# A change to a kernel

A Trainium2 kernel in Tile for eight cores. Each change is traced through the code before it is run; then its result is given, and at the end why.

## The inputs

From the reference program:

~~~python
kernel_name = 'mk_metaformer_d1_conv_nhwc256_r4_10b186'
~~~

The reference program's inputs, by name, type and shape, before any split over the cores:

~~~text
x: bfloat16 [32, 16, 16, 64]
L0_conv_w_q: bfloat16 [1, 1, 64, 256]
L0_conv_w_k: bfloat16 [1, 1, 64, 256]
L0_conv_w_v: bfloat16 [1, 1, 64, 256]
L0_conv_w_local: bfloat16 [3, 3, 256, 256]
L0_conv_b_local: bfloat16 [256]
L0_conv_w_out: bfloat16 [1, 1, 256, 64]
L0_conv_b_out: bfloat16 [64]
L0_ffn_Wg: bfloat16 [64, 8]
L0_ffn_bg: bfloat16 [8]
L0_ffn_W1: bfloat16 [8, 64, 256]
L0_ffn_b1: bfloat16 [8, 256]
L0_ffn_W2: bfloat16 [8, 256, 64]
L0_ffn_b2: bfloat16 [8, 64]
~~~

## The kernel

This version passes the check below. Lines that stand in the diff are not repeated here, as marked.

~~~python
from concourse import mybir
from concourse.libnrt import (
    PhysicalAddress,
    get_dma_mask_from_physical,
    logical_to_physical_core_id,
)
F32, BF, FH = mybir.dt.float32, mybir.dt.bfloat16, mybir.dt.float16
AF, ALU, AX = mybir.ActivationFunctionType, mybir.AluOpType, mybir.AxisListType
PHYS = lambda k, node=0: logical_to_physical_core_id(k, node, trn_type="TRN2")
def input_shard_spec():
    return {"x": (("core_a", "core_b", "hbm"), None, None, None)}
def send_to_root(tc, cc, sem, recv, slot_of, src, first):
    total = sum(
        bin(get_dma_mask_from_physical(PHYS(r), PHYS(0))).count("1") for r in range(1, 8)
    )
    for arm in tc.SwitchCoreId([mybir.EngineType.Pool], n=512):
        r = arm.logical % 8
        if r == 0:
            if first:
                cc.wait_entry_barrier(synchronizes=[recv])
            cc.wait_inc(sem, total, acquire=[recv])
            continue
        root = PHYS(arm.logical - r, arm.node_id_4)
        pa = PhysicalAddress.from_phys(root, node_id=arm.node_id_4)
        cc.remote_dma(
            slot_of(r), src, remote_sem=sem, pid=pa.pnc, routing_id=pa.rid,
            dma_engine_mask=get_dma_mask_from_physical(arm.pa.phys, root),
        )
def kernel(tc, ins, outs):
    nc = tc.nc
    V, S, G, T = nc.vector, nc.scalar, nc.gpsimd, nc.tensor
    flat = lambda a: a.rearrange("b h w c -> (b h w) c")
    xv = flat(ins["x"][:, :, :, :]).rearrange("(h p t) c -> h p t c", h=2, t=4)
    ov = flat(outs[0][:, :, :, :]).rearrange("(r h p t) c -> h p r (t c)", r=8, h=2, t=4)
    from contextlib import ExitStack
    with ExitStack() as es:
        cp = es.enter_context(tc.tile_pool(name="const", bufs=1))
# ... lines 38 to 254 stand in the diff
            pc = med([64, 512])
            for grp in range(2):
                for dc in range(3):
                    T.matmul(out=pc[:].rearrange("c (b r w) -> c b r w", b=2, r=16), lhsT=wc[:, grp, dc],
                             rhs=xpad[:, 2 * h:2 * h + 2, grp:grp + 16, dc:dc + 16],
                             start=grp == 0 and dc == 0, stop=grp == 1 and dc == 2)
# ... lines 261 to 290 stand in the diff
            lg = sm.tile([128, 4, 8], F32, name="lg")
            V.tensor_copy(lg[:], pg[:])
            top = sm.tile([128, 4, 8], F32, name="top")
            for t in range(4):
                V.max(out=top[:, t], in_=lg[:, t])
            d = sm.tile([128, 4], F32, name="d")
# ... lines 297 to 360 stand in the diff
~~~

## The check

Each version is built for the chip and then run in the instruction-level simulator with its race detector on. The run must end, and the outputs must be finite and agree with the reference within bounds. A version can fail by a data race, a semaphore race, a deadlock, NaN or inf, wrong values, a read of memory that it has not written, or a refusal by the build. The simulator fills memory that was never written with NaN and refuses most reads of bytes that still belong to an earlier tile. Tile gives a tile its slot at its first write; tiles of one tag take their slots in the order in which the code first writes them, while other ready work may be reordered; a deadlock over slots is found when the kernel is built.

## Change 1, to the kernel above

~~~diff
--- before.py
+++ after.py
@@ -38,217 +38,211 @@
         wk = es.enter_context(tc.tile_pool(name="work", bufs=2))
         sm = es.enter_context(tc.tile_pool(name="small", bufs=4))
         pb = es.enter_context(tc.psum_pool(name="pbig", bufs=2))
-        pm = es.enter_context(tc.psum_pool(name="pmed", bufs=4))
+        pm = es.enter_context(tc.psum_pool(name="pmed", bufs=3))
+        pc_ = es.enter_context(tc.psum_pool(name="pacc", bufs=1))
         med = lambda shape, dt=F32: pm.tile(shape, dt, name="med", tag="med")
         big = lambda: pb.tile([128, 2, 512], F32, name="big", tag="big")
+        idb = cp.tile([128, 160], BF, name="idb")
+        G.memset(idb[:], 1.0)
+        G.affine_select(out=idb[:], in_=idb[:], pattern=[[-1, 160]], compare_op=ALU.is_equal,
+                        fill=0.0, base=0, channel_multiplier=1)
+        mhalf = cp.tile([128, 4], F32, name="mhalf")
+        G.memset(mhalf[:], -0.5)
         x = [cp.tile([128, 4, 64], BF, name=f"x{h}") for h in range(2)]
-        for h in range(2):
-            nc.sync.dma_start(out=x[h][:], in_=xv[h])
+        nc.sync.dma_start(out=x[0][:], in_=xv[0])
+        nc.scalar.dma_start(out=x[1][:], in_=xv[1])
         wq = cp.tile([64, 256], BF, name="wq")
         wk_ = cp.tile([128, 256], BF, name="wk_")
         wv = cp.tile([64, 256], BF, name="wv")
         sq = lambda k: ins[k][:, :, :, :].rearrange("a b i o -> (a b i) o")
-        nc.scalar.dma_start(out=wv[:], in_=sq("L0_conv_w_v"))
-        nc.scalar.dma_start(out=wq[:], in_=sq("L0_conv_w_q"))
+        nc.sync.dma_start(out=wq[:], in_=sq("L0_conv_w_q"))
         nc.scalar.dma_start(out=wk_[64:128, :], in_=sq("L0_conv_w_k"))
+        nc.sync.dma_start(out=wv[:], in_=sq("L0_conv_w_v"))
         wl = cp.tile([128, 2, 9, 256], BF, name="wl")
         wlv = ins["L0_conv_w_local"][:, :, :, :].rearrange("a b (k i) o -> k i (a b) o", k=2)
         for k in range(2):
             nc.sync.dma_start(out=wl[:, k], in_=wlv[k])
         wo = cp.tile([128, 2, 64], BF, name="wo")
-        nc.gpsimd.dma_start(out=wo[:], in_=sq("L0_conv_w_out").rearrange("(g p) o -> p g o", p=128))
+        G.dma_start(out=wo[:], in_=sq("L0_conv_w_out").rearrange("(g p) o -> p g o", p=128))
         bl = cp.tile([128, 2], BF, name="bl")
-        nc.gpsimd.dma_start(out=bl[:], in_=ins["L0_conv_b_local"][:].rearrange("(g p) -> p g", p=128), allow_slow_non_contiguous=True)
-        bo = cp.tile([1, 64], BF, name="bo")
-        nc.gpsimd.dma_start(out=bo[:], in_=ins["L0_conv_b_out"][:].rearrange("(o c) -> o c", o=1))
+        G.dma_start(out=bl[:], in_=ins["L0_conv_b_local"][:].rearrange("(g p) -> p g", p=128), allow_slow_non_contiguous=True)
         w1 = cp.tile([65, 8, 256], BF, name="w1")
         nc.sync.dma_start(out=w1[0:64], in_=ins["L0_ffn_W1"][:, :, :].rearrange("e d h -> d e h"))
-        nc.gpsimd.dma_start(out=w1[64:65], in_=ins["L0_ffn_b1"][:, :].rearrange("(o e) h -> o e h", o=1))
         w2 = cp.tile([128, 8, 2, 64], BF, name="w2")
         nc.sync.dma_start(out=w2[:], in_=ins["L0_ffn_W2"][:, :, :].rearrange("e (k p) d -> p (e k) d", p=128))
+        bo = cp.tile([1, 64], BF, name="bo")
         wg = cp.tile([65, 8], BF, name="wg")
-        nc.gpsimd.dma_start(out=wg[0:64], in_=ins["L0_ffn_Wg"][:, :])
-        nc.gpsimd.dma_start(out=wg[64:65], in_=ins["L0_ffn_bg"][:].rearrange("(o e) -> o e", o=1))
         b2r = cp.tile([32, 64], BF, name="b2r")
+        nc.sync.dma_start(out=wg[0:64], in_=ins["L0_ffn_Wg"][:, :])
+        nc.sync.dma_start(out=w1[64:65], in_=ins["L0_ffn_b1"][:, :].rearrange("(o e) h -> o e h", o=1))
+        nc.sync.dma_start(out=wg[64:65], in_=ins["L0_ffn_bg"][:].rearrange("(o e) -> o e", o=1))
+        nc.sync.dma_start(out=bo[:], in_=ins["L0_conv_b_out"][:].rearrange("(o c) -> o c", o=1))
         for t in range(4):
-            nc.gpsimd.dma_start(out=b2r[8 * t:8 * t + 8], in_=ins["L0_ffn_b2"][:, :])
-        idb = cp.tile([128, 128], BF, name="idb")
-        G.memset(idb[:], 1.0)
-        G.affine_select(out=idb[:], in_=idb[:], pattern=[[-1, 128]], compare_op=ALU.is_equal,
-                        fill=0.0, base=0, channel_multiplier=1)
-        idh = cp.tile([128, 128], FH, name="idh")
-        V.tensor_copy(idh[:], idb[:])
+            nc.sync.dma_start(out=b2r[8 * t:8 * t + 8], in_=ins["L0_ffn_b2"][:, :])
         ones = cp.tile([128, 128], FH, name="ones")
         V.memset(ones[:], 1.0)
-        mgw = cp.tile([128, 8], F32, name="mgw")
-        V.tensor_reduce(out=mgw[:], in_=idb[:].rearrange("p (b k) -> p k b", k=8), axis=AX.X, op=ALU.add)
-        sel1 = cp.tile([128, 1], F32, name="sel1")
-        V.memset(sel1[:], 0.0)
-        selp = cp.tile([128, 4, 1], F32, name="selp")
-        for c in range(4):
-            V.tensor_reduce(out=selp[:, c], in_=idb[:, 40 * c:40 * c + 8], axis=AX.X, op=ALU.add)
-        V.tensor_reduce(out=sel1[:], in_=selp[:].rearrange("p c o -> p (c o)"), axis=AX.X, op=ALU.add)
-        sel = cp.tile([128, 64], BF, name="sel")
-        V.tensor_copy(sel[:], sel1[:].broadcast_to([128, 64]))
+        vs = [cp.tile([128, 4, 8, 33], FH, name=f"vs{h}") for h in range(2)]
+        for h in range(2):
+            V.memset(vs[h][:, :, :, 32:33], 1.0)
+        idh = cp.tile([128, 128], FH, name="idh")
+        V.tensor_copy(idh[:], idb[:, 0:128])
+        selc = cp.tile([128, 8], F32, name="selc")
+        V.tensor_reduce(out=selc[:], in_=idb[:].rearrange("p (c k) -> p k c", k=40)[:, 0:8], axis=AX.X, op=ALU.add)
+        selk = cp.tile([128, 8, 64], BF, name="selk")
+        V.tensor_copy(selk[:], selc[:].unsqueeze(2).broadcast_to([128, 8, 64]))
         xpad = cp.tile([128, 4, 18, 18], FH, name="xpad")
-        G.memset(xpad[:], 0.0)
         recv = [cp.tile([128, 7, 256], BF, name=f"recv{h}") for h in range(2)]
-        for h in range(2):
-            V.memset(recv[h][:], 0.0)
+        wc = cp.tile([128, 2, 3, 64], FH, name="wc")
+        xa = [cp.tile([65, 512], FH, name=f"xa{h}") for h in range(2)]
         cc = es.enter_context(tc.collective(
             replica_groups=[list(range(8))], shared_outs=[r[:] for r in recv], sems=2))
-        mhalf = cp.tile([128, 4], F32, name="mhalf")
-        G.memset(mhalf[:], -0.5)
-        def layernorm(src, dst, eps):
+        def norm_stats(src, eps):
             st = sm.tile([128, 4, 6], F32, name="st")
+            mv = sm.tile([128, 4, 2], F32, name="mv")
+            rstd = sm.tile([128, 4], F32, name="rstd")
             for t in range(4):
                 V.bn_stats(out=st[:, t], in_=src[:, t])
-            mean = sm.tile([128, 4], F32, name="mean")
-            dif = sm.tile([128, 4], F32, name="dif")
-            rstd = sm.tile([128, 4], F32, name="rstd")
-            V.tensor_tensor(out=mean[:], in0=st[:, :, 1], in1=st[:, :, 4], op=ALU.add)
-            V.tensor_tensor(out=dif[:], in0=st[:, :, 1], in1=st[:, :, 4], op=ALU.subtract)
-            V.tensor_tensor(out=rstd[:], in0=st[:, :, 2], in1=st[:, :, 5], op=ALU.add)
-            V.tensor_scalar(out=mean[:], in0=mean[:], scalar1=0.5, scalar2=None, op0=ALU.mult)
-            V.tensor_tensor(out=dif[:], in0=dif[:], in1=dif[:], op=ALU.mult)
-            V.scalar_tensor_tensor(out=rstd[:], in0=dif[:], scalar=16.0, in1=rstd[:], op0=ALU.mult, op1=ALU.add)
-            V.tensor_scalar(out=rstd[:], in0=rstd[:], scalar1=1.0 / 64, scalar2=eps, op0=ALU.mult, op1=ALU.add)
+            for t in range(4):
+                V.bn_aggr(out=mv[:, t], in_=st[:, t])
+            V.tensor_scalar(out=rstd[:], in0=mv[:, :, 1], scalar1=eps, scalar2=None, op0=ALU.add)
             G.tensor_tensor(out=rstd[:], in0=rstd[:], in1=mhalf[:], op=ALU.pow)
-            xc = wk.tile([128, 4, 64], F32, name="xc")
-            V.tensor_tensor(out=xc[:], in0=src, in1=mean[:].unsqueeze(2).broadcast_to([128, 4, 64]), op=ALU.subtract)
-            V.tensor_tensor(out=dst, in0=xc[:], in1=rstd[:].unsqueeze(2).broadcast_to([128, 4, 64]), op=ALU.mult)
+            return mv, rstd
+        def norm_apply(src, dst, mv, rstd):
+            for t in range(4):
+                V.tensor_scalar(out=dst[:, t], in0=src[:, t], scalar1=mv[:, t, 0:1], scalar2=rstd[:, t:t + 1],
+                                op0=ALU.subtract, op1=ALU.mult)
         wvT = cp.tile([128, 2, 64], BF, name="wvT")
-        pv = med([128, 2, 64], BF)
-        for k in range(2):
-            T.transpose(out=pv[:, k], in_=wv[:, 128 * k:128 * k + 128], identity=idb[0:64, 0:64])
-        V.tensor_copy(wvT[:], pv[:])
-        wc = cp.tile([128, 2, 3, 64], FH, name="wc")
-        G.memset(wc[0:64, 1], 0.0)
         aT = cp.tile([128, 2, 9, 64], FH, name="aT")
-        def fold_weights():
-            for oh in range(2):
-                for lo, hi in ((0, 5), (5, 9)):
-                    pa = med([128, 5, 64])
-                    for tap in range(lo, hi):
-                        for k in range(2):
-                            T.matmul(out=pa[:, tap - lo], lhsT=wl[:, k, tap, 128 * oh:128 * oh + 128],
-                                     rhs=wvT[:, k], start=k == 0, stop=k == 1)
-                    S.copy(aT[:, oh, lo:hi], pa[:, 0:hi - lo])
+        def fold_wv():
+            pv = med([128, 2, 64], BF)
+            for k in range(2):
+                T.transpose(out=pv[:, k], in_=wv[:, 128 * k:128 * k + 128], identity=idb[0:64, 0:64])
+            S.copy(wvT[:], pv[:])
+        def fold_a(oh):
+            for lo, hi in ((0, 5), (5, 9)):
+                pa = med([128, 5, 64])
+                for tap in range(lo, hi):
+                    for k in range(2):
+                        T.matmul(out=pa[:, tap - lo], lhsT=wl[:, k, tap, 128 * oh:128 * oh + 128],
+                                 rhs=wvT[:, k], start=k == 0, stop=k == 1)
+                S.copy(aT[:, oh, lo:hi], pa[:, 0:hi - lo])
+        def fold_b():
             pw = med([128, 2, 3, 64])
             for tap in range(9):
                 dr, dc = divmod(tap, 3)
                 dst = pw[0:64, 0, dc] if dr == 0 else pw[64:128, dr - 1, dc]
                 for oh in range(2):
                     T.matmul(out=dst, lhsT=aT[:, oh, tap], rhs=wo[:, oh], start=oh == 0, stop=oh == 1)
-            V.tensor_copy(wc[0:64, 0], pw[0:64, 0])
-            V.tensor_copy(wc[64:128], pw[64:128])
-        bias = cp.tile([128, 64], F32, name="bias")
-        xb = [cp.tile([128, 4, 64], F32, name=f"xb{h}") for h in range(2)]
-        def fold_bias():
-            blb = cp.tile([128, 2, 128], BF, name="blb")
-            V.tensor_copy(blb[:], bl[:].unsqueeze(2).broadcast_to([128, 2, 128]))
-            pbias = med([128, 64])
-            for g in range(2):
-                T.matmul(out=pbias[:], lhsT=blb[:, g], rhs=wo[:, g], start=g == 0, stop=False)
-            T.matmul(out=pbias[:], lhsT=ones[0:1, :], rhs=bo[:], start=False, stop=True)
-            V.tensor_copy(bias[:], pbias[:])
-            for h in range(2):
-                G.tensor_tensor(out=xb[h][:], in0=x[h][:], in1=bias[:].unsqueeze(1).broadcast_to([128, 4, 64]), op=ALU.add)
+            S.copy(wc[0:64, 0], pw[0:64, 0])
+            S.copy(wc[64:128], pw[64:128])
+        blb = cp.tile([128, 2, 128], BF, name="blb")
         qs = [cp.tile([128, 2, 512], FH, name=f"qs{h}") for h in range(2)]
         ks = [cp.tile([128, 2, 512], FH, name=f"ks{h}") for h in range(2)]
-        vs = [cp.tile([128, 4, 256], FH, name=f"vs{h}") for h in range(2)]
-        def front(h):
+        xw = [cp.tile([128, 512], FH, name=f"xw{h}") for h in range(2)]
+        def transposes(h, mv, rstd):
             xn = wk.tile([128, 4, 64], FH, name="xn")
-            layernorm(x[h][:], xn[:], 1e-6)
+            norm_apply(x[h], xn, mv, rstd)
             px = med([128, 4, 128], FH)
             for t in range(4):
                 T.transpose(out=px[0:64, t], in_=xn[:, t], identity=idh[:])
                 T.transpose(out=px[64:128, t], in_=xn[:, t], identity=idh[:])
-            xw = wk.tile([128, 512], FH, name="xw")
-            V.tensor_copy(xw[:].rearrange("c (w n r g t) -> c w r n g t", w=4, n=2, r=8, g=2),
+            V.tensor_copy(xw[h][:].rearrange("c (w n r g t) -> c w r n g t", w=4, n=2, r=8, g=2),
                           px[:].rearrange("c t (w r n g) -> c w r n g t", w=4, r=8, n=2))
-            for lo, r in ((0, 1), (64, 0)):
-                S.copy(xpad[lo:lo + 64, 2 * h:2 * h + 2, r:r + 16, 1:17].rearrange("c b r (g t) -> c b r g t", t=4),
-                       px[lo:lo + 64].rearrange("c t (b r g) -> c b r g t", b=2, r=16))
+        def pad(h):
+            for b in range(2):
+                for lo, r in ((0, 1), (64, 0)):
+                    for n in range(2):
+                        G.tensor_copy(
+                            xpad[lo:lo + 64, 2 * h + b, r:r + 16, 1 + 8 * n:9 + 8 * n].rearrange("c (m r) w -> c m r w", m=2),
+                            xw[h][lo:lo + 64].rearrange("c (b m n r w) -> c b n m r w", b=2, m=2, n=2, r=8)[:, b, n])
+        def qk(h):
             pq, pk = big(), big()
             for g in range(2):
-                T.matmul(out=pq[:, g], lhsT=wq[:, 128 * g:128 * g + 128], rhs=xw[0:64, :], start=True, stop=True)
-                T.matmul(out=pk[:, g], lhsT=wk_[64:128, 128 * g:128 * g + 128], rhs=xw[64:128, :], start=True, stop=True)
+                T.matmul(out=pq[:, g], lhsT=wq[:, 128 * g:128 * g + 128], rhs=xw[h][0:64, :], start=True, stop=True)
+                T.matmul(out=pk[:, g], lhsT=wk_[64:128, 128 * g:128 * g + 128], rhs=xw[h][64:128, :], start=True, stop=True)
             S.mul(qs[h][:], pq[:], 32.0 ** -0.5)
             V.tensor_copy(ks[h][:], pk[:])
+        def vproj(h):
             for b in range(2):
                 pvv = med([128, 2, 256])
                 for nx in range(2):
                     for ny in range(2):
                         T.matmul(out=pvv[64 * ny:64 * ny + 64, nx],
-                                 lhsT=xw[0:64, 128 * (2 * b + nx) + 64 * ny:128 * (2 * b + nx) + 64 * ny + 64],
+                                 lhsT=xw[h][0:64, 128 * (2 * b + nx) + 64 * ny:128 * (2 * b + nx) + 64 * ny + 64],
                                  rhs=wv[:], start=True, stop=True)
-                S.copy(vs[h][:, 2 * b:2 * b + 2], pvv[:])
+                S.copy(vs[h][:, 2 * b:2 * b + 2, :, 0:32], pvv[:].rearrange("p w (h d) -> p w h d", d=32))
         def win(a, r, g, wp, ny):
             return a[32 * r:32 * r + 32, g, 128 * wp + 64 * ny:128 * wp + 64 * ny + 64]
-        def scores(ps, rr, lhs, rhs, start):
+        def scores(ps, rr, lhs, rhs, mT=None):
             for g in range(2):
                 for wp in range(4):
+                    c, k = 256 * g + 64 * wp, 4 * g + wp
+                    if mT is not None:
+                        for r in (2 * rr, 2 * rr + 1):
+                            for ny in range(2):
+                                T.matmul(out=ps[64 * ny:64 * ny + 64, r % 2, c:c + 64],
+                                         lhsT=selk[32 * r:32 * r + 32, k], rhs=mT[32 * r:32 * r + 32, 64 * ny:64 * ny + 64],
+                                         start=True, stop=False, tile_position=(32 * r, 64 * ny), skip_group_check=True)
                     for r in (2 * rr, 2 * rr + 1):
                         for ny in range(2):
-                            c = 256 * g + 64 * wp
                             T.matmul(out=ps[64 * ny:64 * ny + 64, r % 2, c:c + 64],
                                      lhsT=win(lhs, r, g, wp, ny), rhs=win(rhs, r, g, wp, ny),
-                                     start=start, stop=True, skip_group_check=not start)
-        def attention(h):
-            m4 = wk.tile([128, 4, 4, 8], BF, name="m4")
+                                     start=mT is None, stop=True, skip_group_check=mT is not None)
+        def row_max(h):
             mx = wk.tile([128, 4, 8], F32, name="mx")
             for rr in range(2):
                 ps = big()
-                scores(ps, rr, qs[h], ks[h], True)
+                scores(ps, rr, qs[h], ks[h])
                 V.tensor_reduce(out=mx[:, 2 * rr:2 * rr + 2],
                                 in_=ps[:].rearrange("p r (k j) -> p r k j", j=64), axis=AX.X, op=ALU.max)
+            m4 = wk.tile([128, 4, 4, 8], BF, name="m4")
             V.tensor_scalar(out=m4[:].rearrange("p c r k -> p c (r k)"),
                             in0=mx[:].rearrange("p r k -> p (r k)").unsqueeze(1).broadcast_to([128, 4, 32]),
                             scalar1=-1.0, scalar2=None, op0=ALU.mult)
+            return m4
+        def max_T(m4):
             pmt = med([128, 128], BF)
-            T.transpose(out=pmt[:], in_=m4[:].rearrange("p c r k -> p (c r k)"), identity=idb[:])
-            mr = wk.tile([128, 2, 8, 64], BF, name="mr")
-            for ny in range(2):
-                V.tensor_tensor(out=mr[:, ny], in0=pmt[:, 64 * ny:64 * ny + 64].unsqueeze(1).broadcast_to([128, 8, 64]),
-                                in1=mgw[:].unsqueeze(2).broadcast_to([128, 8, 64]), op=ALU.mult)
+            T.transpose(out=pmt[:], in_=m4[:].rearrange("p c r k -> p (c r k)"), identity=idb[:, 0:128])
+            mT = wk.tile([128, 128], BF, name="mT")
+            V.tensor_copy(mT[:], pmt[:])
+            return mT
+        def probs(h, mT):
             pr = []
             for rr in range(2):
                 ps = big()
-                for r in (2 * rr, 2 * rr + 1):
-                    for ny in range(2):
-                        T.matmul(out=ps[64 * ny:64 * ny + 64, r % 2],
-                                 lhsT=sel[32 * r:32 * r + 32, :],
-                                 rhs=mr[32 * r:32 * r + 32, ny].rearrange("p k i -> p (k i)"), start=True, stop=False,
-                                 tile_position=(32 * r, 64 * ny), skip_group_check=True)
-                scores(ps, rr, ks[h], qs[h], False)
+                scores(ps, rr, ks[h], qs[h], mT)
                 p = wk.tile([128, 2, 2, 4, 64], FH, name=f"p{rr}")
                 S.activation(out=p[:].rearrange("p r g w i -> p r (g w i)"), in_=ps[:], func=AF.Exp)
                 pr.append(p)
+            return pr
+        def attend(h, pr):
+            ot = wk.tile([128, 4, 8, 32], FH, name="ot")
+            for wh in range(2):
+                po = big()
+                for off in range(2):
+                    for r in range(4):
+                        for g in range(2):
+                            for ny in range(2):
+                                w = ny ^ off
+                                lo, hd = 64 * ny, 4 * g + r
+                                T.matmul(out=po[lo:lo + 64, w, 33 * hd:33 * hd + 33],
+                                         lhsT=pr[r // 2][lo:lo + 64, r % 2, g, 2 * wh + w],
+                                         rhs=vs[h][lo:lo + 64, 2 * wh + w, hd], start=True, stop=True,
+                                         tile_position=(lo, lo))
+                pv = po[:, :, 0:264].rearrange("p w (h d) -> p w h d", d=33)
+                rc = sm.tile([128, 2, 8], F32, name="rc")
+                V.reciprocal(rc[:], pv[:, :, :, 32])
+                V.tensor_tensor(out=ot[:, 2 * wh:2 * wh + 2], in0=pv[:, :, :, 0:32],
+                                in1=rc[:].unsqueeze(3).broadcast_to([128, 2, 8, 32]), op=ALU.mult)
+            return ot
+        def untoken(h, ot):
+            pt = med([128, 2, 4, 128], FH)
+            for wp in range(4):
+                for g in range(2):
+                    T.transpose(out=pt[:, g, wp].rearrange("p (r n c) -> p n r c", r=8, n=2),
+                                in_=ot[:, wp, 4 * g:4 * g + 4].rearrange("p h d -> p (h d)"), identity=idh[:])
             o = wk.tile([128, 2, 512], FH, name="o")
-            for ny in range(2):
-                num, den = med([128, 512]), med([128, 512])
-                for r in range(4):
-                    P = pr[r // 2]
-                    lo = 64 * ny
-                    T.matmul(out=den[32 * r:32 * r + 32], lhsT=ones[lo:lo + 64, 0:32],
-                             rhs=P[lo:lo + 64, r % 2].rearrange("p g w i -> p (g w i)"), start=True, stop=True,
-                             tile_position=(lo, 32 * r))
-                for g in range(2):
-                    for wp in range(4):
-                        for r in range(4):
-                            P = pr[r // 2]
-                            lo = 64 * ny
-                            c = 256 * g + 64 * wp
-                            T.matmul(out=num[32 * r:32 * r + 32, c:c + 64],
-                                     lhsT=vs[h][lo:lo + 64, wp, 32 * (4 * g + r):32 * (4 * g + r) + 32],
-                                     rhs=P[lo:lo + 64, r % 2, g, wp], start=True, stop=True,
-                                     tile_position=(lo, 32 * r))
-                rc = wk.tile([128, 512], F32, name="rc")
-                V.reciprocal(rc[:], den[:])
-                ow = o[:].rearrange("p g (w r n c) -> p n (g w) r c", w=4, r=8, n=2)[:, ny]
-                V.tensor_tensor(out=ow, in0=num[:].rearrange("p (w r c) -> p w r c", r=8, c=8),
-                                in1=rc[:].rearrange("p (w r c) -> p w r c", r=8, c=8), op=ALU.mult)
+            S.copy(o[:], pt[:].rearrange("p g w i -> p g (w i)"))
             return o
         cT = [cp.tile([64, 512], FH, name=f"cT{h}") for h in range(2)]
         def conv(h):
@@ -261,30 +255,34 @@
             S.copy(cT[h][:], pc[:])
         def project(h, o):
             acc = med([128, 4, 64])
-            for t in range(4):
-                T.matmul(out=acc[:, t], lhsT=cT[h][:, t::4], rhs=idh[0:64, 0:64], start=True, stop=False)
+            for g in range(2):
+                T.matmul(out=acc[:], lhsT=blb[:, g], rhs=wo[:, g].unsqueeze(1).broadcast_to([128, 4, 64]),
+                         start=g == 0, stop=False, skip_group_check=True)
+            T.matmul(out=acc[:], lhsT=ones[0:1, :], rhs=bo[:].unsqueeze(1).broadcast_to([1, 4, 64]),
+                     start=False, stop=False, skip_group_check=True)
+            for t in range(4):
+                T.matmul(out=acc[:, t], lhsT=cT[h][:, t::4], rhs=idh[0:64, 0:64], start=False, stop=False, skip_group_check=True)
+            for t in range(4):
                 for g in range(2):
-                    T.matmul(out=acc[:, t], lhsT=o[:, g, t::4], rhs=wo[:, g], start=False, stop=g == 1)
+                    T.matmul(out=acc[:, t], lhsT=o[:, g, t::4], rhs=wo[:, g], start=False, stop=g == 1, skip_group_check=True)
             x2 = cp.tile([128, 4, 64], F32, name=f"x2{h}")
-            V.tensor_tensor(out=x2[:], in0=acc[:], in1=xb[h][:], op=ALU.add)
+            V.tensor_tensor(out=x2[:], in0=acc[:], in1=x[h][:], op=ALU.add)
             return x2
         b2b = cp.tile([32, 4, 64], FH, name="b2b")
-        G.tensor_copy(b2b[:], b2r[:].unsqueeze(1).broadcast_to([32, 4, 64]))
-        G.affine_select(out=b2b[:], in_=b2b[:], pattern=[[-8, 4], [0, 64]], compare_op=ALU.is_ge,
-                        fill=0.0, base=0, channel_multiplier=1)
-        G.affine_select(out=b2b[:], in_=b2b[:], pattern=[[8, 4], [0, 64]], compare_op=ALU.is_ge,
-                        fill=0.0, base=7, channel_multiplier=-1)
-        xa = [cp.tile([65, 512], FH, name=f"xa{h}") for h in range(2)]
-        for h in range(2):
-            G.memset(xa[h][64:65, :], 1.0)
+        def build_b2():
+            G.tensor_copy(b2b[:], b2r[:].unsqueeze(1).broadcast_to([32, 4, 64]))
+            G.affine_select(out=b2b[:], in_=b2b[:], pattern=[[-8, 4], [0, 64]], compare_op=ALU.is_ge,
+                            fill=0.0, base=0, channel_multiplier=1)
+            G.affine_select(out=b2b[:], in_=b2b[:], pattern=[[8, 4], [0, 64]], compare_op=ALU.is_ge,
+                            fill=0.0, base=7, channel_multiplier=-1)
         def ffn_in(h, x2):
             xn2 = wk.tile([128, 4, 64], FH, name="xn2")
-            layernorm(x2[:], xn2[:], 1e-5)
+            norm_apply(x2, xn2, *norm_stats(x2, 1e-5))
             px = med([64, 4, 128], FH)
             for t in range(4):
                 T.transpose(out=px[:, t], in_=xn2[:, t], identity=idh[:])
             V.tensor_copy(xa[h][0:64, :], px[:].rearrange("c t p -> c (t p)"))
-        def gates(h, x2):
+        def gates(h):
             pg = med([128, 4, 8])
             for t in range(4):
                 T.matmul(out=pg[:, t], lhsT=xa[h][:, 128 * t:128 * t + 128], rhs=wg[:], start=True, stop=True)
@@ -297,64 +295,122 @@
             V.tensor_tensor(out=d[:], in0=top[:, :, 0], in1=top[:, :, 1], op=ALU.subtract)
             th = sm.tile([128, 4], F32, name="th")
             S.activation(out=th[:], in_=d[:], func=AF.Tanh, scale=0.5)
-            w2nd = sm.tile([128, 4], F32, name="w2nd")
-            V.tensor_scalar(out=w2nd[:], in0=th[:], scalar1=-0.5, scalar2=0.5, op0=ALU.mult, op1=ALU.add)
             bc = lambda a: a.unsqueeze(2).broadcast_to([128, 4, 8])
             m1 = sm.tile([128, 4, 8], F32, name="m1")
             m2 = sm.tile([128, 4, 8], F32, name="m2")
             V.tensor_tensor(out=m1[:], in0=lg[:], in1=bc(top[:, :, 0]), op=ALU.is_ge)
             V.tensor_tensor(out=m2[:], in0=lg[:], in1=bc(top[:, :, 1]), op=ALU.is_ge)
+            w2nd = sm.tile([128, 4], F32, name="w2nd")
+            V.tensor_scalar(out=w2nd[:], in0=th[:], scalar1=-0.5, scalar2=0.5, op0=ALU.mult, op1=ALU.add)
             V.tensor_tensor(out=m1[:], in0=m1[:], in1=bc(th[:]), op=ALU.mult)
             V.tensor_tensor(out=m2[:], in0=m2[:], in1=bc(w2nd[:]), op=ALU.mult)
             w = sm.tile([128, 4, 8], F32, name="w")
             V.tensor_tensor(out=w[:], in0=m1[:], in1=m2[:], op=ALU.add)
             wh = sm.tile([128, 4, 8], FH, name="wh")
             V.tensor_copy(wh[:], w[:])
+            return w, wh
+        def gates_T(wh):
             pt = med([32, 128], FH)
             T.transpose(out=pt[:], in_=wh[:].rearrange("p t e -> p (t e)"), identity=idh[:])
             wT = sm.tile([32, 128], FH, name="wT")
             V.tensor_copy(wT[:], pt[:])
-            pb2 = med([128, 4, 64])
-            T.matmul(out=pb2[:].rearrange("p t c -> p (t c)"), lhsT=wT[:], rhs=b2b[:].rearrange("p t c -> p (t c)"),
-                     start=True, stop=True)
-            acc = cp.tile([128, 4, 64], F32, name=f"acc{h}")
-            V.tensor_tensor(out=acc[:], in0=pb2[:], in1=x2[:], op=ALU.add)
-            return w, acc
-        def ffn(h, w, acc):
+            return wT
+        mvs = [norm_stats(x[h], 1e-6) for h in range(2)]
+        G.memset(xpad[:], 0.0)
+        G.memset(wc[0:64, 1], 0.0)
+        for h in range(2):
+            G.memset(xa[h][64:65, :], 1.0)
+        transposes(0, *mvs[0])
+        qk(0)
+        vproj(0)
+        transposes(1, *mvs[1])
+        pad(0)
+        pad(1)
+        m4_0 = row_max(0)
+        qk(1)
+        vproj(1)
+        V.tensor_copy(blb[:], bl[:].unsqueeze(2).broadcast_to([128, 2, 128]))
+        mT0 = max_T(m4_0)
+        fold_wv()
+        pr0 = probs(0, mT0)
+        fold_a(0)
+        m4_1 = row_max(1)
+        mT1 = max_T(m4_1)
+        ot0 = attend(0, pr0)
+        fold_a(1)
+        fold_b()
+        pr1 = probs(1, mT1)
+        conv(0)
+        o0 = untoken(0, ot0)
+        x20 = project(0, o0)
+        ot1 = attend(1, pr1)
+        conv(1)
+        ffn_in(0, x20)
+        o1 = untoken(1, ot1)
+        x21 = project(1, o1)
+        build_b2()
+        for h in range(2):
+            V.memset(recv[h][:], 0.0)
+        units = [(h, e) for h in range(2) for e in range(8)]
+        groups = [[0, 1], [2, 3], [4, 5], [6], [7]]
+        x2s, wt, ph, ht = [x20, x21], {}, {}, {}
+        acc, pend = {}, []
+        def hidden(u):
+            h, e = units[u]
+            ph[u] = big()
+            for k in range(2):
+                T.matmul(out=ph[u][:, k], lhsT=w1[:, e, 128 * k:128 * k + 128], rhs=xa[h][:], start=True, stop=True)
+        def flush():
+            while pend:
+                h, es_, yw, last = pend.pop(0)
+                for i in range(len(es_)):
+                    T.matmul(out=acc[h][:].rearrange("p t c -> p (t c)"), lhsT=idh[:],
+                             rhs=yw[:, i].rearrange("p t c -> p (t c)"), start=False,
+                             stop=last and i == len(es_) - 1, skip_group_check=True)
+        def finish(h):
             ob = cp.tile([128, 4, 64], BF, name=f"ob{h}")
-            for e in range(8):
-                ph = big()
-                for k in range(2):
-                    T.matmul(out=ph[:, k], lhsT=w1[:, e, 128 * k:128 * k + 128], rhs=xa[h][:], start=True, stop=True)
-                ht = wk.tile([128, 2, 512], FH, name="ht")
-                S.activation(out=ht[:], in_=ph[:], func=AF.Gelu)
-                if e % 2 == 0:
-                    py = med([128, 2, 4, 64])
-                for t in range(4):
-                    for k in range(2):
-                        T.matmul(out=py[:, e % 2, t], lhsT=ht[:, k, 128 * t:128 * t + 128], rhs=w2[:, e, k],
-                                 start=k == 0, stop=k == 1)
-                if e % 2 == 1:
-                    yw = wk.tile([128, 2, 4, 64], F32, name="yw")
-                    wb = w[:, :, e - 1:e + 1].rearrange("p t e -> p e t").unsqueeze(3).broadcast_to([128, 2, 4, 64])
-                    V.tensor_tensor(out=yw[:], in0=py[:], in1=wb, op=ALU.mult)
-                    V.tensor_tensor(out=acc[:], in0=acc[:], in1=yw[:, 0], op=ALU.add)
-                    V.tensor_tensor(out=ob[:] if e == 7 else acc[:], in0=acc[:], in1=yw[:, 1], op=ALU.add)
-            return ob
-        front(0)
-        front(1)
-        fold_weights()
-        fold_bias()
-        conv(0)
-        conv(1)
-        o = [attention(0), attention(1)]
-        x2 = [project(h, o[h]) for h in range(2)]
-        for h in range(2):
-            ffn_in(h, x2[h])
-        wa = [gates(h, x2[h]) for h in range(2)]
-        for h in range(2):
-            ob = ffn(h, *wa[h])
+            V.tensor_tensor(out=ob[:], in0=acc[h][:], in1=x2s[h][:], op=ALU.add)
             obf = ob[:].rearrange("p t c -> p (t c)")
             send_to_root(tc, cc, cc.sems[h], recv[h][:], lambda r: recv[h][:, r - 1], obf, h == 0)
             nc.sync.dma_start(out=ov[h][:, 0], in_=obf)
             nc.sync.dma_start(out=ov[h][:, 1:8], in_=recv[h][:])
+        hidden(0)
+        hidden(1)
+        wts = {}
+        for u, (h, e) in enumerate(units):
+            ht[u] = wk.tile([128, 2, 512], FH, name="ht")
+            S.activation(out=ht[u][:], in_=ph[u][:], func=AF.Gelu)
+            if u == 0:
+                wt[0] = gates(0)
+                ffn_in(1, x21)
+                wts[0] = gates_T(wt[0][1])
+            if u == 3:
+                wt[1] = gates(1)
+            if u == 5:
+                wts[1] = gates_T(wt[1][1])
+            if u + 2 < len(units):
+                hidden(u + 2)
+            if e == 0:
+                acc[h] = pc_.tile([128, 4, 64], F32, name="acc", tag="acc")
+            gi = next(i for i, g in enumerate(groups) if e in g)
+            grp = groups[gi]
+            if e == grp[0]:
+                py = med([128, 2, 4, 64])
+            i = e - grp[0]
+            for t in range(4):
+                for k in range(2):
+                    T.matmul(out=py[:, i, t], lhsT=ht[u][:, k, 128 * t:128 * t + 128], rhs=w2[:, e, k],
+                             start=k == 0, stop=k == 1)
+            if e == 0:
+                T.matmul(out=acc[h][:].rearrange("p t c -> p (t c)"), lhsT=wts[h][:],
+                         rhs=b2b[:].rearrange("p t c -> p (t c)"), start=True, stop=False, skip_group_check=True)
+            flush()
+            if e == grp[-1]:
+                n = len(grp)
+                yw = wk.tile([128, 2, 4, 64], FH, name="yw")
+                wb = wt[h][0][:, :, grp[0]:grp[0] + n].rearrange("p t e -> p e t").unsqueeze(3).broadcast_to([128, n, 4, 64])
+                V.tensor_tensor(out=yw[:, 0:n], in0=py[:, 0:n], in1=wb, op=ALU.mult)
+                pend.append((h, grp, yw, e == 7))
+            if e == 7:
+                flush()
+                finish(h)
~~~

### Trace

1. Hunks in order.
 - Pools: `pmed` goes from 4 to 3 slots, and the new `pacc` has 1.
 - Constants: `idb` is 160 wide; `selc`/`selk` replace `mgw`/`sel`; `vs` gains a 33rd column per head. Small loads move queues, and the `recv` memsets move below the collective.
 - `norm_stats`/`norm_apply` replace `layernorm`.
 - `pad` runs on Pool from `xw`.
 - `scores` seeds each 64-column block with the negated maximum.
 - `attend`/`untoken` replace the transposed attention output.
 - `project` adds the bias in PSUM.
 - The main sequence is interleaved, with `units`, `groups`, `pend` and one `acc` tile per half.

2. PSUM space. `big` is [128, 2, 512] F32, 4096 bytes or 2 banks, times 2 slots = 4 banks. `med` takes 3 and `pacc` 1. The total is 8, exactly the bank count.

3. Does `selk` pick the right row? `idb[p, j]` is 1 where j = p. `selc[p,k]` sums `idb[p, 40c+k]` over c = 0..3, so it is 1 at p = 40c+k, k < 8. `m4` is `p c r k`, so after the transpose the row is 32c+8r+k, and c = r gives 40r+k. For r = 0, k = 0 that is row 0; for r = 2, k = 3, row 83, inside 64:96; for r = 3, k = 7, row 127. Column block `256 * g + 64 * wp` reduces to k = 4g+wp in `row_max`, the same k as in `scores`. Each seed is the negated maximum of query i in window (wp, ny), added down all 64 key rows. This matches.

4. Do the `start=True` seeds break an open group? The PSUM page says a starting matmul clears bits over its whole bank in the quadrants it writes, not data. For g=0, wp=0 four seeds go to banks r%2 = 0, 1 and halves ny = 0, 1: four disjoint bank/quadrant regions. Their four score matmuls follow with `start=False` and add. Only then does wp=1 clear the bits; the wp=0 columns are finished and keep their data. The last trip (g=1, wp=3, c=448) ends at 512. Bank r%2 is fed by one row tile, 32r, per `ps`.

5. `attend`. The key operand is `pr[r // 2][lo:lo+64, r % 2, g, 2*wh+w]`, [64 keys, 64 queries]; the right side is `vs[h][lo:lo+64, 2*wh+w, hd]`, [64, 33]. Column 32 was set to 1.0 by `V.memset(vs[h][:, :, :, 32:33], 1.0)`, and `vproj` fills 0:32, so all 33 are written. Outputs run from column 0 to 33·7+33 = 264, exactly the range read, with column 32 the denominator. Do two row tiles meet in a bank? With off=0, ny=0 uses bank 0 and ny=1 bank 1; off=1 swaps them. At the turn, row tile 64 writes bank 1 on partitions 64–127 while row tile 0 writes bank 1 on 0–63. The quadrants differ; the measured collision is for one bank and quadrant. This is a residual doubt, since the vendor sentence on row tiles speaks of the bank alone.

6. `untoken`. The input row is 64n+8r+c, and the output view `(r n c) -> p n r c` sends it to 16r+8n+c, the order that `o` had before. The transpose writes 2-byte elements in pairs; its innermost runs are 8 elements, even and 16-byte aligned, so every pair is an aligned word. Channels are (hd−4g)·32+d, as `wo` expects.

7. `pad`. `xw` index is (b m n r w). For b=0, n=0, lo=0: rows 1..16, columns 1..8 from [m, r, w], image row 8m+r, column w. For b=1, n=1, lo=64: rows 0..15, columns 9..16. All eight calls per half cover the interior; `G.memset(xpad[:], 0.0)` precedes them in code. Both partition halves of `xw` are written from `px`.

8. Norm. `bn_aggr` reduces six statistics to mean and variance; adding eps and raising to −0.5 equals the old sum, (16·dif² + M2)/64. Scalars are F32 [128,1] slices. `st`, `mv`, `rstd` are each allocated four times with four slots.

9. `project`. The first bias matmul starts over all 256 columns; everything after has `start=False`, so bits are set and the conv and attention terms add. `x[h]` replaces `xb[h]`; the bias is counted once. `blb` is written by Vector from `bl` before the first `project`.

10. Slots in the unit loop. `hidden(0)`, `hidden(1)` fill both `big` slots; `hidden(2)` comes after the Gelu of u=0. `py` of group [2,3] is first written at u=2 and read at u=3; between them `gates(1)` takes one `med` slot: two of three. At u=5 `gates_T` does likewise. `ht` and `yw`, two slots each, are freed by matmuls earlier in code. `acc[0]` is read in `finish(0)` at u=7; `acc[1]` is first written at u=8. Every release precedes the next need.

11. `acc` contents. u=0 starts it with `wts[0]`, ready since `gates_T` ran at the same u. The flush at u=2 adds experts 0, 1; u=4, 6 add 2–5; u=7 adds 6, then after its own `yw` adds 7 with stop. Single-expert groups use n=1 and read only `py[:, 0:1]` and `yw[:, 0]`. For u=8, `wts[1]` exists since u=5, and `hidden(8)`, issued at u=6, has `xa[1]` from u=0. All eight weighted terms arrive once.

12. `recv`. `V.memset(recv[h][:], 0.0)` now stands after `tc.collective(... shared_outs ...)`. Could a peer's write come before the root's memset? Both memsets precede `finish(0)`, where the root calls `cc.wait_entry_barrier(synchronizes=[recv])`; only `recv[0]` is named there. `recv[1]` is cleared by the next Vector instruction. When the ready signal leaves is not in the printed lines, and the Trainium skill does not say. If it leaves at the barrier call, the named tile is ordered; if at creation, a race on `recv` would be possible. No printed line shows the failure, and none closes it fully for `recv[1]`.

13. Weighing. Layouts, accumulation bits, slots and coverage all agree. The riskiest new access is the late clearing of `recv`, leaning on `synchronizes=[recv]`; after it come the row-tile turn in `attend` and the four-dimensional transpose output. The forecast is that the version passes, with a data race on `recv` as the chief alternative.

Verdict before the run: it passes the check (chance of passing: 69 in 100).

### Result

The version failed with a data race.

~~~text
concourse.bass_interp.WorkerRaceCondition: Worker process crashed during simulation: 1 (exit code 1)
Worker 1 raised bass_rust.RaceCondition: Multi-core race on recv0_162: prior op issued by core 0, current op issued by core 1 (detected on core 0)
WRITE(recv0_162) without proper synchronization with prior op WRITE(recv0_162) which is core 0 DVE instruction #4, but this WRITE is only synchronized with core 0 DVE instructions through #0.
Prior Instruction I-1033 : DVE Memset wait:S[DMAHOSTGEN0_88]>=16 out=[dt.uint32@recv0_162_set:[[896, 128], [1, 896]]] mode=Const constant=0  update:S[DVE_88]++1 layer=timed_kernel
Current Instruction I-1267 :  PL RemoteDMAHostgenTriggerAnt wait:S[monotonic_255]>=R[Pool_monotonic_255_cnt] out=[dt.bfloat16@recv0_162_set:[[1792, 128], [1, 256]]] in=[dt.bfloat16@ob0_1258_set:[[256, 128], [1, 256]]] local_sem_update=SyncUpdate(sync_type='semaphore', id=124, ant_name='DMAHOSTGEN1_88', update_mode='sem-add-imm', update_value=16, update_reg=None) dma_engine_masks=[65535] alu_ops=[0] n_srcs=[1] n_dsts=[1] dst_core_ids=[4] dst_routing_ids=[0] dst_write_sems=[101] dst_write_sem_names=['collective_0_88'] src_core_ids=[256] src_read_sems=[256] src_read_sem_names=['']  layer=timed_ke [cut]
Prior Instruction Traceback:
File "kernel.py", line 353, in kernel
V.memset(recv[h][:], 0.0)
Current Instruction Traceback:
File "kernel.py", line 416, in kernel
finish(h)
File "kernel.py", line 374, in finish
send_to_root(tc, cc, cc.sems[h], recv[h][:], lambda r: recv[h][:, r - 1], obf, h == 0)
File "kernel.py", line 25, in send_to_root
cc.remote_dma(
~~~

## Trying a fix

Step 12 named this fault. Instruction I-1033, core 0's `V.memset(recv[h][:], 0.0)` and DVE #4, stands after `tc.collective`; core 1's send I-1267 is ordered only through DVE #0. Both `recv` tiles need clearing before the collective shares them, as in the passing version.

~~~diff
--- before.py
+++ after.py
@@ -93,4 +93,6 @@
         xpad = cp.tile([128, 4, 18, 18], FH, name="xpad")
         recv = [cp.tile([128, 7, 256], BF, name=f"recv{h}") for h in range(2)]
+        for h in range(2):
+            V.memset(recv[h][:], 0.0)
         wc = cp.tile([128, 2, 3, 64], FH, name="wc")
         xa = [cp.tile([65, 512], FH, name=f"xa{h}") for h in range(2)]
@@ -350,6 +352,4 @@
         x21 = project(1, o1)
         build_b2()
-        for h in range(2):
-            V.memset(recv[h][:], 0.0)
         units = [(h, e) for h in range(2) for e in range(8)]
         groups = [[0, 1], [2, 3], [4, 5], [6], [7]]
~~~

Both clears again precede the creation of the collective, the order in which the passing version shared these tiles, so a peer's send should be ordered after them, for `recv0` and `recv1` alike. No tile, slot or PSUM bank is added; the clears only move earlier on Vector. What remains is a second fault that the race hid, most likely in values or in the row-tile turn of `attend`. A pass is likely. Chance of passing: 87 in 100.

The patched version passed the check.

The run bears out the cause: with both clears above `tc.collective` the check passes. The patch cures the fault and keeps the rest of change 1, giving up only the late place of the clears. Both `recv` tiles are mended, though no run tested `recv[1]` alone, and the printed code shows no further place of this kind. The patched version was not run on a chip.

## Why change 1 failed

The message carries the deciding rule: a peer's write needs an order after the root's own earlier write to the same bytes. `cc.wait_inc` cannot supply it, since it counts the arrivals of the peers' sends and so can order only what comes after them. Before change 1, the place of the clears above `tc.collective` protected them; the mechanism behind that is not in the printed code.

On a chip nothing orders core 1's send after this memset either, so a memset that came late would clear rows that a peer had already delivered; this was not run.

The trace in hindsight. Step 12 reached the right place and lines, but step 13 then forecast a pass. Step 12 left open when readiness leaves and leaned on "If it leaves at the barrier call, the named tile is ordered", treating `synchronizes=[recv]` as cover for the first half. The race came on exactly that tile, so the hint that only `recv[1]` was left open was also wrong; the message says nothing about `recv[1]`.

The printed code gave the warning. Change 1 kept `recv` above the collective and moved only its clearing below, and the sender arm shows no wait on the root's memset: `if first:` stands inside `if r == 0:`. Step 12 also judged the memsets by their place in the code: standing before `finish(0)` fixes no order against another core's write, and "cleared by the next Vector instruction" takes code order for issue order, which Tile does not promise for ready work.

The other doubt, the row-tile turn in `attend` (step 5), stands in lines that the patched version keeps, and the check passed with them. The counts in steps 2, 10 and 11 hold on recount.

To carry over. When a change moves a root's own write to a shared receive buffer across the line that opens the collective over it, find what orders each peer's write after that write. A later entry-barrier call that names the buffer did not do so here.
